# A change to a kernel

A Trainium2 kernel in raw Bass. Each change is traced through the code before it is run; then its result is given, and at the end why.

## The inputs

From the reference program:

~~~python
kernel_name = 'mk_cond_seq_d2_seqx_r2_79ede9'
~~~

The reference program's inputs, by name, type and shape:

~~~text
x: float32 [64, 128, 512]
cond_2048: float32 [64, 1024]
mask_BxSx1_fk1: float32 [64, 128, 1]
mask_BxS_ff1: float32 [64, 128]
L0_cond_ln_w: float32 [512]
L0_cond_ln_b: float32 [512]
L0_cond_Wq: float32 [512, 512]
L0_cond_bq: float32 [512]
L0_cond_Wk: float32 [512, 512]
L0_cond_bk: float32 [512]
L0_cond_Wv: float32 [512, 512]
L0_cond_bv: float32 [512]
L0_cond_W_emb: float32 [1024, 1024]
L0_cond_b_emb: float32 [1024]
L0_cond_ln2_w: float32 [512]
L0_cond_ln2_b: float32 [512]
L0_cond_W_out: float32 [512, 512]
L0_cond_b_out: float32 [512]
L1_cond_norm_w: float32 [512]
L1_cond_norm_b: float32 [512]
L1_cond_q_w: float32 [512, 512]
L1_cond_q_b: float32 [512]
L1_cond_k_w: float32 [512, 512]
L1_cond_k_b: float32 [512]
L1_cond_v_w: float32 [512, 512]
L1_cond_v_b: float32 [512]
L1_cond_emb_w: float32 [1024, 1024]
L1_cond_emb_b: float32 [1024]
L1_cond_sb_norm_w: float32 [512]
L1_cond_sb_norm_b: float32 [512]
L1_cond_out_w: float32 [512, 512]
L1_cond_out_b: float32 [512]
~~~

## The kernel

This version passes the check below. Parts that the changes do not touch are left out, as marked.

~~~python
from contextlib import ExitStack
from itertools import islice, zip_longest
import concourse.bass as bass
from concourse import mybir
F32 = mybir.dt.float32
F32R = mybir.dt.float32r
ALU = mybir.AluOpType
ACT = mybir.ActivationFunctionType
AX_X = mybir.AxisListType.X
P = 128
PAIR = 2
# ... lines 12 to 21 stand in the diff
    return pair * per + k
def f32(ap):
    return ap.bitcast(F32)
def build(nc, T, out):
    x_d, cond_d = T["x"], T["cond_2048"]
    B, S, D = x_d.shape
    TE = cond_d.shape[1]
    NP = B // PAIR
    C = D // P
    H0, H1 = 8, 16
    HC = H1 // C
    D0, D1 = D // H0, D // H1
    KE = TE // P
    assert S == P and D1 == 32 and D0 == 64 and NP > 4
    x1_d = nc.dram_tensor("x_between_layers", [B, S, D], F32).ap()
    mask_d = nc.dram_tensor("mask_parts", [2, 2, B, S], F32).ap()
    root = ExitStack()
    with root:
        def sem(name):
            return root.enter_context(nc.semaphore(name))
        def sb(ctx, name, shape, dt=F32):
            return ctx.enter_context(nc.sbuf_tensor(name, shape, dt))
        ps = [root.enter_context(nc.psum_tensor(f"bank{i}", [P, 512], F32)) for i in range(8)]
        w_hi = sb(root, "w_hi", [P, 4, C, D], F32R)
        w_lo = sb(root, "w_lo", [P, 4, C, D], F32R)
        ident = sb(root, "ident", [P, P])
        ones = sb(root, "ones", [1, P])
        bias_all = sb(root, "bias_all", [P, 3, D])
        half_gain = sb(root, "half_gain", [P, 2, C, B])
# ... lines 51 to 56 stand in the diff
        eps = sb(root, "eps", [P, 2])
        neg_half = sb(root, "neg_half", [P, 2])
        vec_rows = {}
        at = 0
# ... lines 61 to 66 left out
        n_vec = at
        def vcol(name, c):
# ... lines 69 to 74 left out
        raw1_in = [sem(f"raw1_in{n}") for n in range(4)]
        bias1_ps, stored0 = sem("bias1_ps"), sem("l0_stored")
        with ExitStack() as both:
            raw1 = [sb(both, f"raw1_{n}", [P, C, D]) for n in range(4)]
# ... lines 79 to 86 stand in the diff
                       [vcol("L1_cond_norm_b", c) for c in range(C)], stored0, B, NP, D, C, H0, D0)
            second_weights(nc, mats[1], T, sem, sb, ps, w_hi, w_lo, raw1, raw1_in, ones, bias_all, qk_bias, vec,
# ... lines 89 to 95 stand in the diff
    for c in range(C):
        last = nc.scalar.activation(w_hi[:, n, c, :], raw[n][:, c, :], ACT.Copy, scale=gain(c))
    return last
def low_part_of(nc, w_hi, w_lo, raw, n, C, gain):
    if gain is None:
        return nc.vector.tensor_tensor(w_lo[:, n], raw[n][:], f32(w_hi[:, n]), ALU.subtract)
    for c in range(C):
        last = nc.vector.scalar_tensor_tensor(w_lo[:, n, c, :], raw[n][:, c, :], gain(c), f32(w_hi[:, n, c, :]),
# ... lines 104 to 110 stand in the diff
        mask_in = sb(ctx, "mask_in", [B, 2, P])
        mask_top = sb(ctx, "mask_top", [B, 2])
        mask_hi = sb(ctx, "mask_hi", [B, 2, P], F32R)
        mask_lo = sb(ctx, "mask_lo", [B, 2, P], F32R)
        cond = sb(ctx, "cond", [B, KE * P])
        cond_tanh = sb(ctx, "cond_tanh", [B, KE * P])
# ... lines 117 to 124 left out
        shift = sb(ctx, "shift", [P, 2, C, B])
        small_in, small_in2 = sem("small_in"), sem("small_in2")
        bias_loaded = sem("bias_loaded0")
        raw_in = [sem(f"raw_in0_{n}") for n in range(4)]
        emb_in = [sem(f"emb_in{q}") for q in range(EMB_PARTS)]
        zeroed, cleared = sem("zeroed"), sem("cleared0")
        ident_ready = sem("ident_ready")
# ... lines 132 to 137 stand in the diff
        bias_all_ps = sem("bias_all_ps0")
        emb_ps, emb_copied = sem("emb_ps"), sem("emb_copied")
        emb_T_ps, emb_step = sem("emb_T_ps"), sem("emb_step")
        EMB_BANKS, EMB_T_BANKS = (4, 5), (2, 1)
        BIAS_BANKS = (3, 6, 7)
        off = vec_rows["L0_cond_ln_b"][0]
# ... lines 144 to 192 left out
        def _(act):
            act.wait_ge(small_in, 16 * len(loads))
            nc.scalar.activation(cond_tanh[:], cond[:], ACT.Tanh, scale=0.5).then_inc(tanh_ready, 1)
            act.wait_ge(vec_ps, 1)
            nc.scalar.activation(vec[:, 0:2 * C], ps[0][:, 0:2 * C], ACT.Copy).then_inc(vec_ready, 1)
            act.wait_ge(mask_ps, 1)
            nc.scalar.activation(mask_col[:], ps[1][:, 0:2 * B].rearrange("p (l b) -> p l b", l=2), ACT.Copy)
# ... lines 200 to 205 stand in the diff
                high_part(nc, w_hi, raw, n, C, gain(n)).then_inc(split, 1)
            act.wait_ge(vec_ps, 2)
            nc.scalar.activation(vec[:, 2 * C:n_vec], ps[0][:, 2 * C:n_vec], ACT.Copy).then_inc(vec_ready, 1)
            for k in range(3):
                act.wait_ge(bias_all_ps, k + 1)
                nc.scalar.activation(bias_all[:, k, :], ps[BIAS_BANKS[k]][:, :], ACT.Copy)
        @block.vector
        def _(dve):
# ... lines 214 to 217 left out
            dve.wait_ge(mask_ps, 1)
            nc.vector.tensor_scalar(mask_in[:], mask_in[:], -1.0, 1.0, ALU.mult, ALU.add).then_inc(mask_step, 1)
            dve.wait_ge(mask_step, 1)
            nc.vector.tensor_scalar(mask_in[:], mask_in[:], BIG, None, ALU.mult).then_inc(mask_step, 1)
# ... lines 222 to 246 left out
            for n, pre in enumerate((("L0_cond_b_emb", "L0_cond_ln2_w", "L0_cond_ln2_b"),
# ... lines 248 to 254 left out
                for c in range(C):
                    at = (c % 2) * P + (c // 2) * B
# ... lines 257 to 269 left out
                nc.vector.tensor_scalar(half_shift[:, n], shift[:, n], 0.5, None, ALU.mult).then_inc(emb_step, 1)
        @block.tensor
        def _(pe):
            pe.wait_ge(ident_ready, 1)
            pe.wait_ge(small_in, 16 * len(loads))
            nc.tensor.transpose(ps[0][:, 0:2 * C], vec_in[:], ident[0:2 * C, 0:2 * C]).then_inc(vec_ps, 1)
            for n in range(2):
                last = nc.tensor.transpose(ps[1][:, n * B:(n + 1) * B], mask_in[:, n, :], ident[0:B, 0:B])
            last.then_inc(mask_ps, 1)
            pe.wait_ge(cond_step, 1)
            for k in range(KE):
# ... lines 281 to 286 stand in the diff
                for c in range(C):
                    last = nc.tensor.matmul(ps[BIAS_BANKS[n]][0:1, :], vec[:, off + c:off + c + 1], raw[n][:, c, :],
                                            start=(c == 0), stop=(c == C - 1))
                last.then_inc(bias_ps, 1)
            pe.wait_ge(small_in2, 16 * len(loads2))
            rest = n_vec - 2 * C
            nc.tensor.transpose(ps[0][:, 2 * C:n_vec], vec_in2[:], ident[0:rest, 0:rest]).then_inc(vec_ps, 1)
            pe.wait_ge(cond_ready, 1)
            def emb_turned(n):
                pe.wait_ge(emb_copied, n + 1)
                for c in range(C):
                    last = nc.tensor.transpose(ps[EMB_T_BANKS[n]][:, c * P:(c + 1) * P],
                                               emb_rows[:, c * P:(c + 1) * P], ident[:])
                last.then_inc(emb_T_ps, 1)
# ... lines 301 to 306 stand in the diff
                        last = nc.tensor.matmul(ps[EMB_BANKS[q // 4]][B * t:B * t + B, at:at + DE], cond_T[:, k, :],
                                                w_emb[(q + t) % EMB_RING][:, k, :], start=(k == 0),
                                                stop=(k == KE - 1), tile_position=(0, B * t))
# ... lines 310 to 318 left out
def second_weights(nc, mats, T, sem, sb, ps, w_hi, w_lo, raw, raw_in, ones, bias_all, qk_bias, vec, vec_rows, vcol,
# ... lines 320 to 385 left out
def run(steps):
    last = None
    for last in steps:
        pass
    return last
# ... lines 391 to 393 left out
def woven(one, other, n=None):
    for _ in islice(zip_longest(one, other), n):
        pass
# ... lines 397 to 402 left out
def layer0(nc, ctx, sem, sb, ps, x_d, x1_d, xr, x_in, w_hi, w_lo, ident, bias_all, key_bias,
           half_gain, half_shift, mask_col, mask_d, eps, neg_half, next_w, next_raw, next_in, next_bias_ps,
           next_norm_b, stored, B, NP, D, C, H, DH):
    Q, K, V, O = range(4)
    BQ, BV, BO = range(3)
    HB = 2
    DV = DH + 1
    DY = P + HB
    A_BANKS = (6, 2)
    xn = sb(ctx, "xn", [P, PAIR, D])
# ... lines 413 to 437 left out
    rstd = sb(ctx, "rstd", [P, PAIR])
# ... lines 439 to 442 left out
    mask_rows = sb(ctx, "mask_rows", [P, RING, PAIR * P], F32R)
# ... lines 444 to 453 left out
        def load_masks(pair, slot):
            for n, r in enumerate((64, 96)):
                sp.dma_start(f32(mask_rows[r:r + 1, slot, :]),
                             mask_d[0, n, bass.ds(pair * PAIR, PAIR)].rearrange("b t -> (b t)").unsqueeze(0))\
                    .then_inc(s["masks_in"], 16)
        load_masks(0, 0)
        load_masks(1, 1)
        for w, dst, arrived in zip(next_w, next_raw, next_in):
# ... lines 462 to 489 left out
        def norm(pair):
            pool.wait_ge(s["var"], seq(1, pair, 1))
            inverse_root(1, mv, ve, rstd, s["var_eps"], s["rstd"], pair)
# ... lines 493 to 540 left out
        def norm(pair, slot):
            dve.wait_ge(s["rstd"], seq(1, pair, 1))
            for b in range(PAIR):
                nc.vector.tensor_scalar(xn[:, b], xr[:, slot, b], mv[:, b, 0:1], rstd[:, b:b + 1], ALU.subtract,
                                        ALU.mult).then_inc(s["xn"], 1)
        def x_low(pair, banks):
            for b in range(PAIR):
                dve.wait_ge(s["xT_hi"], seq(PAIR, pair, b + 1))
                nc.vector.tensor_tensor(xT_lo[:, :, b, :], banks[b][:, :].rearrange("p (c t) -> p c t", c=C),
                                        f32(xT_hi[:, :, b, :]), ALU.subtract).then_inc(s["xT_lo"], 1)
# ... lines 551 to 661 left out
    def _(act):
        def x_high(pair, banks):
            for b in range(PAIR):
                act.wait_ge(s["xT_ps"], seq(PAIR, pair, b + 1))
                nc.scalar.activation(xT_hi[:, :, b, :], banks[b][:, :].rearrange("p (c t) -> p c t", c=C),
                                     ACT.Copy).then_inc(s["xT_hi"], 1)
        def key_exps(i):
            for j in range(2):
                act.wait_ge(s["k_neg"], seq(2, i, j + 1))
                for c in (2 * j, 2 * j + 1):
                    for b in range(PAIR):
                        at = (c - 2 * j) * PAIR * P + b * P
                        last = nc.scalar.activation(k_exp[:, c, b, :], ps[j][:, at:at + P], ACT.Exp,
                                                    bias=k_neg[:, c, b:b + 1])
# ... lines 676 to 679 left out
        def gates(prev):
            act.wait_ge(s["gains"], seq(1, prev, 1))
            for b in range(PAIR):
                act.wait_ge(s["z_ps"], seq(PAIR, prev, b + 1))
                for c in range(C):
                    last = nc.scalar.activation(g[:, b, c, :], ps[6 + b][:, c * P:(c + 1) * P], ACT.Identity,
                                                scale=gains[:, 0, c, b:b + 1], bias=gains[:, 1, c, b:b + 1])
# ... lines 687 to 719 left out
    def _(pe):
        pe.wait_ge(s["preset"], 2)
        def x_transposed(pair):
            for b in range(PAIR):
                pe.wait_ge(s["xn"], seq(PAIR, pair, b + 1))
                for c in range(C):
                    last = nc.tensor.transpose(ps[2 + b][:, c * P:(c + 1) * P], xn[:, b, c * P:(c + 1) * P], ident[:])
                last.then_inc(s["xT_ps"], 1)
# ... lines 728 to 733 left out
        def out_rows(prev, b):
            pe.wait_ge(s["h_lo"], seq(PAIR, prev, b + 1))
            done = None
            for done in project_rows(nc, w_hi, w_lo, O, h_hi, h_lo, b, ps[b], C):
                yield
            done.then_inc(s["o_ps"], 1)
        def weights_turned(i, b):
            pe.wait_ge(s["q_exp"], seq(PAIR, i, b + 1))
            pe.wait_ge(s["v"], seq(PAIR, i, PAIR))
            for c in range(C):
                done = nc.tensor.transpose(ps[(6, 4)[b]][:, c * P:(c + 1) * P], q_exp[:, b, c * P:(c + 1) * P],
                                           ident[:])
            done.then_inc(s["q_tr"], 1)
            for c in range(C):
                done = nc.tensor.transpose(ps[(7, 5)[b]][:, c * P:(c + 1) * P], k_exp[:, c, b, :], ident[:])
            done.then_inc(s["k_tr"], 1)
        x_transposed(0)
        def body(i, first, more, last):
            pe.wait_ge(s["masks_in"], 64 if first else seq(32, i, 32))
            for f in range(C):
                dst = ps[f // 2][:, (f % 2) * PAIR * P:(f % 2 + 1) * PAIR * P]
# ... lines 755 to 758 left out
                done = run(project_features(nc, w_hi, w_lo, K, f, xT_hi, xT_lo, dst, C, False))
# ... lines 760 to 775 left out
            outputs1 = () if first else out_rows(i - 1, 1)
            run(islice(outputs1, 7))
            for b in range(PAIR):
# ... lines 779 to 782 left out
                for c in range(C):
                    for r in range(2):
                        rows = slice(DH * r, DH * r + DH)
                        done = nc.tensor.matmul(ps[A_BANKS[b]][rows, c * DV:(c + 1) * DV], k_rows[:, b, c, rows],
                                                v[:, b, 2 * c + r, :], start=True, stop=True,
                                                tile_position=(0, DH * r))
                done.then_inc(s["att_ps"], 1)
            run(outputs1)
            for b in range(PAIR):
                banks = ((4, 5), (6, 7))[b]
                pe.wait_ge(s["att"], seq(PAIR, i, b + 1))
                for c in range(C):
                    done = nc.tensor.matmul(ps[banks[c // 2]][:, (c % 2) * DY:(c % 2 + 1) * DY], qT[:, b, c, :],
                                            att[:, b, c, :], start=True, stop=True)
                done.then_inc(s["y_ps"], 1)
# ... lines 798 to 807 left out
        next_bias(0)
        z_transposed(NP - 1)
        next_bias(1)
# ... lines 811 to 817 stand in the diff
    HY = H // 2
# ... lines 819 to 832 stand in the diff
    g = sb(ctx, "g1", [P, PAIR, C, P])
    th = sb(ctx, "th1", [P, PAIR, C, P])
# ... lines 835 to 837 left out
    y_out = sb(ctx, "y_out", [P, PAIR, D])
# ... lines 839 to 844 left out
    rstd = sb(ctx, "rstd1", [P, PAIR])
    rstd_y = sb(ctx, "rstd_y1", [P, PAIR])
    gains = sb(ctx, "gains1", [P, 2, C, PAIR])
    mask_now = sb(ctx, "mask_now1", [P, PAIR])
    v_bias = sb(ctx, "v_bias1", [P, PAIR, D])
# ... lines 850 to 897 stand in the diff
                sp.wait_ge(s["stored"], seq(16 * PAIR, i - 1, 16 * PAIR))
# ... lines 899 to 904 stand in the diff
        sp.wait_ge(s["stored"], seq(16 * PAIR, NP - 1, 16 * PAIR))
    @block.gpsimd
    def _(pool):
        def end_rstd(prev, b):
            pool.wait_ge(s["y_var"], seq(PAIR, prev, b + 1))
            nc.gpsimd.tensor_tensor(ve_y[:, b:b + 1], mv_y[:, b, 1:2], eps[:, 0:1], ALU.add).then_inc(s["y_var_eps"], 1)
            pool.wait_ge(s["y_var_eps"], seq(PAIR, prev, b + 1))
            nc.gpsimd.tensor_tensor(rstd_y[:, b:b + 1], ve_y[:, b:b + 1], neg_half[:, 0:1],
                                    ALU.pow).then_inc(s["y_rstd"], 1)
        def end_gains(prev):
            nc.gpsimd.tensor_copy(gains[:, 0], half_gain[:, 1, :, bass.ds(prev * PAIR, PAIR)])
            nc.gpsimd.tensor_copy(gains[:, 1], half_shift[:, 1, :, bass.ds(prev * PAIR, PAIR)]).then_inc(s["gains"], 1)
        def norm(pair):
            pool.wait_ge(s["var"], seq(1, pair, 1))
            nc.gpsimd.tensor_tensor(ve[:], mv[:, :, 1], eps[:], ALU.add).then_inc(s["var_eps"], 1)
            pool.wait_ge(s["var_eps"], seq(1, pair, 1))
            nc.gpsimd.tensor_tensor(rstd[:], ve[:], neg_half[:], ALU.pow).then_inc(s["rstd"], 1)
        def biases(pair, slot, first):
            pool.wait_ge(s["xn"], seq(PAIR, pair, PAIR))
            if not first:
                pool.wait_ge(s["top"], seq(PAIR * C, pair - 1, PAIR * C))
# ... lines 926 to 930 left out
            nc.gpsimd.tensor_copy(mask_now[:], mask_col[:, 1, bass.ds(pair * PAIR, PAIR)]).then_inc(s["masks"], 1)
            pool.wait_ge(s["masks"], seq(1, pair, 1))
            for b in range(PAIR):
# ... lines 934 to 943 stand in the diff
                norm(i + 1)
            if not first:
# ... lines 946 to 951 stand in the diff
        end_rstd(NP - 1, 1)
    @block.vector
    def _(dve):
        def row_stats(pair, slot):
            dve.wait_ge(x_in, seq(16, pair, 16) if not isinstance(pair, int) or pair > 0 else 32)
            for b in range(PAIR):
                nc.vector.bn_stats(stats[:, b], xr[:, slot, b]).then_inc(s["stats"], 1)
# ... lines 959 to 963 left out
        def norm(pair, slot):
            dve.wait_ge(s["rstd"], seq(1, pair, 1))
            for b in range(PAIR):
                nc.vector.tensor_scalar(xn[:, b], xr[:, slot, b], mv[:, b, 0:1], rstd[:, b:b + 1], ALU.subtract,
                                        ALU.mult).then_inc(s["xn"], 1)
        def x_low(pair, b):
# ... lines 970 to 989 stand in the diff
            dve.wait_ge(s["y_ps"], seq(PAIR, prev, b + 1))
            nc.vector.reciprocal(p_sum[:, b, :].rearrange("p (c a) -> p c a", c=C),
                                 ps[banks[1]][:, 0:P].rearrange("p (a r) -> p r a", a=HC)[:, 0:C, :])\
                .then_inc(s["p_sum"], 1)
            dve.wait_ge(s["p_sum"], seq(PAIR, prev, b + 1))
# ... lines 995 to 999 left out
            nc.vector.bn_stats(stats_y[:, b], z[:, b]).then_inc(s["y_stats"], 1)
            dve.wait_ge(s["y_stats"], seq(PAIR, prev, b + 1))
            nc.vector.tensor_copy(seen[:], eps[:, 0:1])
            nc.vector.bn_aggr(mv_y[:, b], stats_y[:, b]).then_inc(s["y_var"], 1)
        def values(i, b, first):
# ... lines 1005 to 1008 left out
            nc.vector.scalar_tensor_tensor(v[:, b, :, 0:DH], ps[V_BANKS[b]][:, :].rearrange("p (h d) -> p h d", h=H),
                                           mask_now[:, b:b + 1], v_bias[:, b].rearrange("p (h d) -> p h d", h=H),
                                           ALU.mult, ALU.add).then_inc(s["v"], 1)
        def end_norm(prev, b):
            dve.wait_ge(s["y_rstd"], seq(PAIR, prev, b + 1))
            nc.vector.tensor_scalar(z[:, b], z[:, b], mv_y[:, b, 0:1], rstd_y[:, b:b + 1], ALU.subtract,
                                    ALU.mult).then_inc(s["z"], 1)
        def end_silu(prev, b):
            dve.wait_ge(s["tanh"], seq(PAIR, prev, b + 1))
            nc.vector.scalar_tensor_tensor(hs[:, b], th[:, b], 1.0, g[:, b], ALU.add, ALU.mult).then_inc(s["silu"], 1)
        def low_part(prev, b):
            dve.wait_ge(s["h_hi"], seq(PAIR, prev, b + 1))
            nc.vector.tensor_tensor(h_lo[:, :, b, :], hs[:, b], f32(h_hi[:, :, b, :]),
                                    ALU.subtract).then_inc(s["h_lo"], 1)
        def end_add(prev, slot, b):
            if isinstance(prev, int) and prev > 0:
                dve.wait_ge(s["stored"], seq(16 * PAIR, prev - 1, 16 * PAIR))
            dve.wait_ge(s["o_ps"], seq(PAIR, prev, b + 1))
# ... lines 1027 to 1032 stand in the diff
            last = nc.vector.memset(one_col[:, c, c:c + 1], 1.0)
        last.then_inc(s["preset"], 1)
        nc.vector.memset(p_sum[:], 1.0).then_inc(s["out"], PAIR)
        norm(0, 0)
# ... lines 1037 to 1076 stand in the diff
        for b in range(PAIR):
            end_outputs(NP - 1, b)
            end_norm(NP - 1, b)
        for b in range(PAIR):
            end_silu(NP - 1, b)
        for b in range(PAIR):
            low_part(NP - 1, b)
        for b in range(PAIR):
            end_add(NP - 1, (NP - 1) % RING, b)
    @block.scalar
    def _(act):
        def x_high(pair, b):
# ... lines 1089 to 1113 stand in the diff
                                 ACT.Copy).then_inc(s["yT"], 1)
            nc.scalar.activation(prob[:, b, C, :], ps[Y_BANKS[b][1]][:, 0:P], ACT.Copy).then_inc(s["yT"], 1)
        def gate(prev, b):
# ... lines 1117 to 1119 left out
            for c in range(C):
                last = nc.scalar.activation(g[:, b, c, :], ps[Z_BANKS[b]][:, c * P:(c + 1) * P], ACT.Identity,
                                            scale=gains[:, 0, c, b:b + 1], bias=gains[:, 1, c, b:b + 1])
# ... lines 1123 to 1125 left out
            nc.scalar.activation(th[:, b], g[:, b], ACT.Tanh).then_inc(s["tanh"], 1)
        def h_high(prev, b):
            act.wait_ge(s["silu"], seq(PAIR, prev, b + 1))
# ... lines 1129 to 1167 stand in the diff
        shift_out(NP - 1, 1)
        exps(NP - 1, 0)
        exps(NP - 1, 1)
# ... lines 1171 to 1173 left out
            gate(NP - 1, b)
            tanh(NP - 1, b)
        for b in range(PAIR):
# ... lines 1177 to 1193 stand in the diff
                last = nc.tensor.transpose(ps[Z_BANKS[b]][:, c * P:(c + 1) * P], z[:, b, c * P:(c + 1) * P], ident[:])
            last.then_inc(s["z_ps"], 1)
        def out_rows(prev, b):
            pe.wait_ge(s["h_lo"], seq(PAIR, prev, b + 1))
            done = None
            for done in project_rows(nc, w_hi, w_lo, O, h_hi, h_lo, b, ps[O_BANKS[b]], C):
                yield
            done.then_inc(s["o_ps"], 1)
        def projected(i, n, chunks):
            for f in chunks:
                dst = ps[QK_BANKS[n][f // 2]][:, (f % 2) * PAIR * P:(f % 2 + 1) * PAIR * P]
                done = None
                for done in project_features(nc, w_hi, w_lo, n, f, xT_hi, xT_lo, dst, C, True):
# ... lines 1207 to 1231 stand in the diff
                for a in range(HC):
                    last = nc.tensor.matmul(ps[Y_BANKS[b][0]][DH * a:DH * a + DH, c * P:(c + 1) * P],
                                            v[:, b, HC * c + a, :], prob[:, b, HC * c + a, :], start=True, stop=True,
                                            tile_position=(0, DH * a))
            last.then_inc(s["yT_ps"], 1)
            for c in range(C):
                for a in range(HC):
                    last = nc.tensor.matmul(ps[Y_BANKS[b][1]][DH * a:DH * a + DH, 0:P], one_col[:, c, :],
                                            prob[:, b, HC * c + a, :], start=(c == 0), stop=(c == C - 1),
                                            tile_position=(0, DH * a))
            last.then_inc(s["yT_ps"], 1)
        def turned(prev, b):
            for q in range(C + 1):
                if q == 0 or q == C:
                    pe.wait_ge(s["yT"], seq(2 * PAIR, prev, 2 * b + (1 if q == 0 else 2)))
                dst = ps[Y_BANKS[b][0]][:, q * P:(q + 1) * P] if q < C else ps[Y_BANKS[b][1]][:, 0:P]
                last = nc.tensor.transpose(dst, prob[:, b, q, :], ident[:])
# ... lines 1249 to 1273 stand in the diff
                if not first and f % 2 == 0:
                    pe.wait_ge(s["top"], seq(PAIR * C, i - 1, C + f // 2 + 1))
                keys = projected(i, 1, (f,))
                if not first and f == 1:
                    run(islice(keys, 4))
# ... lines 1279 to 1282 left out
            run(projected(i, 0, (0, 1)))
            if not first:
                mixed(i - 1, 0)
            run(projected(i, 0, (2,)))
# ... lines 1287 to 1313 stand in the diff
            weight_scores(NP - 1, b)
        for b in range(PAIR):
            mixed(NP - 1, b)
        for b in range(PAIR):
            run(turned(NP - 1, b))
# ... lines 1319 to 1343 left out
~~~

## The check

Each version is built for the chip and then run in the instruction-level simulator with its race detector on. The run must end, and the outputs must be finite and agree with the reference within bounds. A version can fail by a data race, a semaphore race, a deadlock, NaN or inf, wrong values, a read of memory that it has not written, or a refusal by the build. The simulator fills memory that was never written with NaN and refuses most reads of bytes that still belong to an earlier tile. The race detector takes semaphore waits and drains, with what follows from them, as order. Queue order serves between TensorE's matmuls and transposes, except in the row-tile case below; on another engine it does not order a compute instruction's write after an earlier compute instruction's read, whatever the distance. It also counts as data races, when nothing orders them, two engines on one PSUM bank and 32-partition quadrant, reads included; two matmuls from different row tiles of one tiling mode into one bank and quadrant; and two Pool instructions in which different Q7 cores both read or both write the same 16 partitions, the cores being counted from each operand's start partition. A wait on an engine's compute instruction covers its earlier compute instructions. Most reads of SBUF or PSUM bytes last written under another tensor's name are refused, padding included.

## Change 1, to the kernel above

~~~diff
--- before.py
+++ after.py
@@ -12,10 +12,6 @@
 RING = 3
 BIG = -1000000.0
 EPS = 1e-5
-ROW_MASK = 96
-ROW_SHIFT = 98
-K_SCORE = 98
-K_SHIFTED = 99
 def load_rows(sp, x, xr, pair, slot, arrived):
     sp.dma_start(xr[:, slot], x[bass.ds(pair * PAIR, PAIR)].rearrange("b t d -> t b d")).then_inc(arrived, 16)
 def seq(per, pair, k):
@@ -51,6 +47,7 @@
         half_shift = sb(root, "half_shift", [P, 2, C, B])
         vec = sb(root, "vec", [P, 64])
         mask_col = sb(root, "mask_col", [P, 2, B])
+        mask_off = sb(root, "mask_off", [P, B])
         qk_bias = sb(root, "qk_bias", [P, 2, C])
         xr = sb(root, "xr", [P, RING, PAIR, D])
         x_in = [sem("l0_x_in"), sem("l1_x_in")]
@@ -79,8 +76,8 @@
             with ExitStack() as ctx:
                 key_bias = sb(ctx, "key_bias", [P, D], F32R)
                 setup(nc, mats[0], T, sem, sb, ps, ident, ones, w_hi, w_lo, bias_all, key_bias, half_gain,
-                      half_shift, vec, vec_rows, n_vec, vcol, mask_col, mask_d, eps, neg_half, x_d, xr, x_in[0],
-                      raw1, B, D, C, KE)
+                      half_shift, vec, vec_rows, n_vec, vcol, mask_col, mask_off, mask_d, eps, neg_half, x_d, xr,
+                      x_in[0], raw1, B, D, C, KE)
                 layer0(nc, ctx, sem, sb, ps, x_d, x1_d, xr, x_in[0], w_hi, w_lo, ident, bias_all, key_bias,
                        half_gain, half_shift, mask_col, mask_d, eps, neg_half,
                        [T[w] for w, _ in mats[1]], raw1, raw1_in, bias1_ps,
@@ -89,7 +86,7 @@
                            vec_rows, vcol, x1_d, xr, x_in[1], bias1_ps, stored0, B, D, C)
         with ExitStack() as ctx:
             layer1(nc, ctx, sem, sb, ps, x1_d, out, xr, x_in[1], w_hi, w_lo, ident, bias_all, qk_bias,
-                   half_gain, half_shift, mask_col, mask_d, eps, neg_half, B, NP, D, C, HC, H1, D1)
+                   half_gain, half_shift, mask_col, mask_off, mask_d, eps, neg_half, B, NP, D, C, HC, H1, D1)
 def high_part(nc, w_hi, raw, n, C, gain):
     if gain is None:
         return nc.scalar.activation(w_hi[:, n], raw[n][:], ACT.Copy)
@@ -104,7 +101,8 @@
                                               ALU.mult, ALU.subtract)
     return last
 def setup(nc, mats, T, sem, sb, ps, ident, ones, w_hi, w_lo, bias_all, key_bias, half_gain, half_shift,
-          vec, vec_rows, n_vec, vcol, mask_col, mask_d, eps, neg_half, x_d, xr, x_in, emb_room, B, D, C, KE):
+          vec, vec_rows, n_vec, vcol, mask_col, mask_off, mask_d, eps, neg_half, x_d, xr, x_in, emb_room, B, D, C,
+          KE):
     with ExitStack() as ctx:
         vec_in = sb(ctx, "vec_in", [2 * C, P])
         vec_in2 = sb(ctx, "vec_in2", [n_vec - 2 * C, P])
@@ -132,6 +130,7 @@
         consts_ready = sem("consts_ready")
         vec_ps, vec_ready = sem("vec_ps"), sem("vec_ready")
         mask_ps, mask_step, mask_out = sem("mask_ps"), sem("mask_step"), sem("mask_out")
+        mask_off_ready = sem("mask_off_ready")
         tanh_ready, cond_step = sem("tanh_ready"), sem("cond_step")
         cond_ps, cond_ready = sem("cond_ps"), sem("cond_ready")
         bias_ps, bias_step, split = sem("bias_ps0"), sem("bias_step0"), sem("split0")
@@ -200,6 +199,8 @@
             act.wait_ge(cond_ps, 1)
             nc.scalar.activation(cond_T[:], ps[2][:, 0:KE * B].rearrange("p (k b) -> p k b", k=KE),
                                  ACT.Copy, scale=0.5).then_inc(cond_ready, 1)
+            act.wait_ge(mask_ps, 2)
+            nc.scalar.activation(mask_off[:], ps[EMB_BANKS[1]][:, 0:B], ACT.Copy).then_inc(mask_off_ready, 1)
             act.wait_ge(vec_ready, 1)
             for n in range(4):
                 act.wait_ge(raw_in[n], 16)
@@ -281,6 +282,8 @@
                 last = nc.tensor.transpose(ps[2][:, k * B:(k + 1) * B], cond_tanh[:, k * P:(k + 1) * P],
                                            ident[0:B, 0:B])
             last.then_inc(cond_ps, 1)
+            pe.wait_ge(mask_step, 4)
+            nc.tensor.transpose(ps[EMB_BANKS[1]][:, 0:B], mask_in[:, 1, :], ident[0:B, 0:B]).then_inc(mask_ps, 1)
             pe.wait_ge(vec_ready, 1)
             for n in range(3):
                 pe.wait_ge(raw_in[n], 16)
@@ -301,6 +304,8 @@
             for q in range(0, EMB_PARTS, 2):
                 for t in range(2):
                     pe.wait_ge(emb_in[q + t], 16)
+                if q == 4:
+                    pe.wait_ge(mask_off_ready, 1)
                 at = (q % 4) // 2 * DE
                 for k in range(KE):
                     for t in range(2):
@@ -811,7 +816,7 @@
         for b in range(PAIR):
             run(out_rows(NP - 1, b))
 def layer1(nc, ctx, sem, sb, ps, x1_d, out, xr, x_in, w_hi, w_lo, ident, bias_all, qk_bias,
-           half_gain, half_shift, mask_col, mask_d, eps, neg_half, B, NP, D, C, HC, H, DH):
+           half_gain, half_shift, mask_col, mask_off, mask_d, eps, neg_half, B, NP, D, C, HC, H, DH):
     Q, K, V, O = range(4)
     BV, BO = 1, 2
     HB = 512 // P
@@ -819,14 +824,15 @@
     xn = sb(ctx, "xn1", [P, PAIR, D])
     xT_hi = sb(ctx, "xT_hi1", [P, C, PAIR, P], F32R)
     xT_lo = sb(ctx, "xT_lo1", [P, C, PAIR, P], F32R)
-    parts = sb(ctx, "parts", [P, 4, C, PAIR, P], F32R)
-    Q_LO, Q_HI, K_HI, K_LO = range(4)
-    HI, LO = (Q_HI, K_HI), (Q_LO, K_LO)
-    stack = sb(ctx, "stack", [P, 2, HC, C, PAIR, P], F32R)
+    qk = sb(ctx, "qk", [P, 2, C, PAIR, P])
+    mask_rows = sb(ctx, "mask_rows1", [P, PAIR * P], F32R)
+    mask_add = sb(ctx, "mask_add", [P, PAIR])
+    one_rows = sb(ctx, "one_rows", [P, P], F32R)
+    chunk_of = sb(ctx, "chunk_of", [P, DH])
     v = sb(ctx, "v1", [P, PAIR, H, DH])
     one_col = sb(ctx, "one_col", [P, C, DH])
-    top = sb(ctx, "top", [P, PAIR, H])
-    top_T = sb(ctx, "top_T", [H, PAIR, P], F32R)
+    top = sb(ctx, "top", [P, PAIR, P])
+    top_T = sb(ctx, "top_T", [P, PAIR, C, P], F32R)
     prob = sb(ctx, "prob", [P, PAIR, H, P])
     p_sum = sb(ctx, "p_sum", [P, PAIR, H])
     z = sb(ctx, "z1", [P, PAIR, D])
@@ -850,48 +856,31 @@
     seen = sb(ctx, "seen1", [P, 1])
     s = {n: sem("l1_" + n) for n in (
         "preset", "rows_preset", "stats", "var", "var_eps", "rstd", "xn", "xT_ps", "xT_hi", "xT_lo", "masks", "v_bias", "x_biased",
-        "qk_ps", "qk_hi", "qk_lo", "stack", "v_ps", "v", "s_ps", "top", "top_ps", "top_T",
-        "shift0", "shift1", "w_ps", "prob", "yT_ps", "yT", "y_ps", "p_sum", "y", "y_stats", "y_var", "y_var_eps", "y_rstd", "z",
+        "qk_ps", "k", "q", "masks_in", "mask_add", "v_ps", "v", "s_ps", "top", "top_ps", "top_T", "w_ps", "prob", "yT_ps", "yT", "y_ps", "p_sum", "y", "y_stats", "y_var", "y_var_eps", "y_rstd", "z",
         "z_ps", "gains", "g", "tanh", "silu", "h_hi", "h_lo", "o_ps", "out", "stored")}
-    STACK_DMAS = HC * 6 + 1
     QK_BANKS = ((0, 1), (2, 3))
     W_BANKS = (4, 5, 6, 7)
     Y_BANKS = ((4, 5), (6, 7))
-    V_BANKS = (2, 3)
+    V_BANKS = (4, 6)
     S_BANKS = (0, 1, 2, 3)
     S_ORDER = ((0, 1, 2, 3), (2, 3, 0, 1))
-    Z_BANKS = (4, 5)
-    O_BANKS = (4, 5)
+    Z_BANKS = (5, 4)
+    O_BANKS = (5, 4)
     X_BANKS = (7, 6)
-    T_BANKS = (7, 6)
-    Z_AFTER = 11
+    T_BANKS = (7, 0)
     block = ctx.enter_context(nc.Block())
     @block.sync
     def _(sp):
-        sp.wait_ge(s["rows_preset"], 1)
-        def restack(i, first):
-            if not first:
-                sp.wait_ge(s["w_ps"], seq(PAIR * C, i - 1, PAIR * C))
-            sp.dma_start(f32(stack[ROW_MASK:ROW_MASK + 2, 1]).rearrange("r a c b t -> r (a c) (b t)"),
-                         mask_d[1, :, bass.ds(i * PAIR, PAIR)].rearrange("r b t -> r (b t)").unsqueeze(1)
-                         .broadcast_to([2, H, PAIR * P])).then_inc(s["stack"], 16)
-            def rows(side, part, r):
-                for a in range(HC):
-                    sp.dma_start(f32(stack[DH * r:DH * r + DH, side, a]),
-                                 f32(parts[DH * a:DH * a + DH, part])).then_inc(s["stack"], 16)
-            sp.wait_ge(s["qk_hi"], seq(2 * C, i, C))
-            rows(1, K_HI, 0)
-            rows(1, K_HI, 1)
-            sp.wait_ge(s["qk_lo"], seq(2 * C, i, C))
-            rows(1, K_LO, 2)
-            sp.wait_ge(s["qk_hi"], seq(2 * C, i, 2 * C))
-            rows(0, Q_HI, 0)
-            rows(0, Q_HI, 2)
+        def load_masks(pair):
+            for a in range(HC):
+                sp.dma_start(f32(mask_rows[DH * a:DH * a + 2, :]),
+                             mask_d[1, :, bass.ds(pair * PAIR, PAIR)].rearrange("r b t -> r (b t)"))\
+                    .then_inc(s["masks_in"], 16)
         def store(prev, b):
             sp.wait_ge(s["out"], seq(PAIR, prev + 1, b + 1))
             sp.dma_start(out[prev * PAIR + b], y_out[:, b]).then_inc(s["stored"], 16)
+        load_masks(0)
         def body(i, first, more, last):
-            restack(i, first)
             if not first:
                 store(i - 1, 0)
                 store(i - 1, 1)
@@ -899,6 +888,10 @@
             if more:
                 sp.wait_ge(x_in, seq(16, i, 32))
                 load_rows(sp, x1_d, xr, i + 2, (i + 2) % RING, x_in)
+            if not last:
+                sp.wait_ge(s["s_ps"], seq(PAIR * C, i, PAIR * C))
+                sp.wait_ge(s["masks_in"], seq(16 * HC, i, 16 * HC))
+                load_masks(i + 1)
         bodies(sp, NP, body)
         store(NP - 1, 0)
         store(NP - 1, 1)
@@ -934,10 +927,12 @@
                 last = nc.gpsimd.tensor_tensor(v_bias[:, b], bias_all[:, BV, :],
                                                mask_now[:, b:b + 1].broadcast_to([P, D]), ALU.mult)
             last.then_inc(s["v_bias"], 1)
+        def mask_column(pair, first):
+            if not first:
+                pool.wait_ge(s["prob"], seq(PAIR * C, pair - 1, PAIR * C))
+            nc.gpsimd.tensor_copy(mask_add[:], mask_off[:, bass.ds(pair * PAIR, PAIR)]).then_inc(s["mask_add"], 1)
+        nc.gpsimd.memset(f32(one_rows[:]), 1.0).then_inc(s["rows_preset"], 1)
         norm(0)
-        pool.wait_ge(s["rstd"], 1)
-        nc.gpsimd.memset(f32(stack[ROW_MASK:ROW_MASK + 3]), 1.0).then_inc(s["rows_preset"], 1)
-        pool.wait_ge(s["rows_preset"], 1)
         def body(i, first, more, last):
             biases(i, i % RING, first)
             if not last:
@@ -946,6 +941,7 @@
                 end_rstd(i - 1, 0)
                 end_gains(i - 1)
                 end_rstd(i - 1, 1)
+            mask_column(i, first)
         bodies(pool, NP, body)
         end_rstd(NP - 1, 0)
         end_gains(NP - 1)
@@ -970,20 +966,23 @@
             dve.wait_ge(s["xT_hi"], seq(PAIR, pair, b + 1))
             nc.vector.tensor_tensor(xT_lo[:, :, b, :], ps[X_BANKS[b]][:, :].rearrange("p (c t) -> p c t", c=C),
                                     f32(xT_hi[:, :, b, :]), ALU.subtract).then_inc(s["xT_lo"], 1)
-        def qk_low(i, n, chunks):
-            for c in chunks:
+        def keys_out(i, first):
+            if not first:
+                dve.wait_ge(s["w_ps"], seq(PAIR * C, i - 1, PAIR * C))
+            for c in range(C):
                 if c % 2 == 0:
-                    dve.wait_ge(s["qk_hi"], seq(2 * C, i, (1 - n) * C + c + 2))
+                    dve.wait_ge(s["qk_ps"], seq(C, i, c // 2 + 1))
                 at = (c % 2) * PAIR * P
-                nc.vector.scalar_tensor_tensor(
-                    parts[:, LO[n], c].rearrange("p b t -> p (b t)"), ps[QK_BANKS[n][c // 2]][:, at:at + PAIR * P],
-                    qk_bias[:, n, c:c + 1], f32(parts[:, HI[n], c]).rearrange("p b t -> p (b t)"), ALU.add,
-                    ALU.subtract).then_inc(s["qk_lo"], 1)
+                done = nc.vector.tensor_scalar(qk[:, K, c].rearrange("p b t -> p (b t)"),
+                                               ps[QK_BANKS[K][c // 2]][:, at:at + PAIR * P], qk_bias[:, K, c:c + 1],
+                                               None, ALU.add)
+                if c % 2:
+                    done.then_inc(s["k"], 1)
         def maxima(i, b, banks):
-            for j in banks:
-                dve.wait_ge(s["s_ps"], seq(PAIR * C, i, b * C + S_ORDER[b].index(j) + 1))
-                nc.vector.tensor_reduce(top[:, b, :].rearrange("p (a c) -> p a c", c=C)[:, :, j],
-                                        ps[S_BANKS[j]][:, :].rearrange("p (h t) -> p h t", h=HB), AX_X, ALU.max,
+            for a in banks:
+                dve.wait_ge(s["s_ps"], seq(PAIR * C, i, b * C + S_ORDER[b].index(a) + 1))
+                nc.vector.tensor_reduce(top[:, b, DH * a:DH * a + C],
+                                        ps[S_BANKS[a]][:, :].rearrange("p (c t) -> p c t", c=C), AX_X, ALU.max,
                                         negate=True).then_inc(s["top"], 1)
         def end_outputs(prev, b):
             banks = Y_BANKS[b]
@@ -1027,6 +1026,8 @@
             dve.wait_ge(s["x_biased"], seq(1, prev, 1))
             nc.vector.tensor_tensor(y_out[:, b], ps[O_BANKS[b]][:, :], xr[:, slot, b], ALU.add).then_inc(s["out"], 1)
         row_stats(0, 0)
+        nc.vector.memset(top[:], 0.0)
+        nc.vector.reduce_sum(chunk_of[:], ident[:].rearrange("p (a r) -> p r a", a=HC), AX_X)
         nc.vector.memset(one_col[:], 0.0).then_inc(s["preset"], 1)
         dve.wait_ge(s["preset"], 1)
         for c in range(C):
@@ -1037,40 +1038,35 @@
         x_low(0, 0)
         x_low(0, 1)
         def body(i, first, more, last):
-            qk_low(i, 1, range(C))
             if not last:
                 row_stats(i + 1, (i + 1) % RING)
-            qk_low(i, 0, (0, 1))
+                norm(i + 1, (i + 1) % RING)
+            keys_out(i, first)
             if not first:
                 end_outputs(i - 1, 0)
-            qk_low(i, 0, (2, 3))
-            if not last:
-                norm(i + 1, (i + 1) % RING)
-            if not first:
                 end_norm(i - 1, 0)
                 end_outputs(i - 1, 1)
             values(i, 0, first)
-            if not first:
+            maxima(i, 0, (0,))
+            if not first:
+                end_silu(i - 1, 0)
                 end_norm(i - 1, 1)
-                end_silu(i - 1, 0)
+            maxima(i, 0, (1,))
+            if not first:
                 low_part(i - 1, 0)
             values(i, 1, first)
-            maxima(i, 0, (0,))
+            maxima(i, 0, (2, 3))
             if not first:
                 end_silu(i - 1, 1)
-            maxima(i, 0, (1,))
+            if not last:
+                x_low(i + 1, 0)
             if not first:
                 low_part(i - 1, 1)
-            maxima(i, 0, (2,))
-            if not last:
-                x_low(i + 1, 0)
-            maxima(i, 0, (3,))
-            if not first:
                 end_add(i - 1, (i - 1) % RING, 0)
-            maxima(i, 1, (2,))
+            maxima(i, 1, (2, 3))
             if not last:
                 x_low(i + 1, 1)
-            maxima(i, 1, (3, 0, 1))
+            maxima(i, 1, (0, 1))
             if not first:
                 end_add(i - 1, (i - 1) % RING, 1)
         bodies(dve, NP, body)
@@ -1089,25 +1085,24 @@
             act.wait_ge(s["xT_ps"], seq(PAIR, pair, b + 1))
             nc.scalar.activation(xT_hi[:, :, b, :], ps[X_BANKS[b]][:, :].rearrange("p (c t) -> p c t", c=C),
                                  ACT.Copy).then_inc(s["xT_hi"], 1)
-        def qk_high(i, n, chunks):
+        def queries_out(i, chunks):
             for c in chunks:
                 if c % 2 == 0:
-                    act.wait_ge(s["qk_ps"], seq(C, i, (1 - n) * 2 + c // 2 + 1))
+                    act.wait_ge(s["qk_ps"], seq(C, i, 2 + c // 2 + 1))
                 at = (c % 2) * PAIR * P
-                nc.scalar.activation(parts[:, HI[n], c].rearrange("p b t -> p (b t)"),
-                                     ps[QK_BANKS[n][c // 2]][:, at:at + PAIR * P], ACT.Identity,
-                                     bias=qk_bias[:, n, c:c + 1]).then_inc(s["qk_hi"], 1)
-        def query_low_rows(i):
-            act.wait_ge(s["qk_lo"], seq(2 * C, i, 2 * C))
+                done = nc.scalar.activation(qk[:, Q, c].rearrange("p b t -> p (b t)"),
+                                            ps[QK_BANKS[Q][c // 2]][:, at:at + PAIR * P], ACT.Identity,
+                                            bias=qk_bias[:, Q, c:c + 1])
+                if c % 2:
+                    done.then_inc(s["q"], 1)
+        def exps(prev, b):
+            if b == 0:
+                act.wait_ge(s["mask_add"], seq(1, prev, 1))
             for a in range(HC):
-                act.dma_start(f32(stack[DH:2 * DH, 0, a]),
-                              f32(parts[DH * a:DH * a + DH, Q_LO])).then_inc(s["stack"], 16)
-        def exps(prev, b):
-            for j in range(C):
-                act.wait_ge(s["w_ps"], seq(PAIR * C, prev, b * C + j + 1))
-                nc.scalar.activation(prob[:, b, HB * j:HB * j + HB, :],
-                                     ps[W_BANKS[j]][:, :].rearrange("p (h t) -> p h t", h=HB),
-                                     ACT.Exp).then_inc(s["prob"], 1)
+                act.wait_ge(s["w_ps"], seq(PAIR * C, prev, b * C + a + 1))
+                nc.scalar.activation(prob[:, b].rearrange("p (c a) t -> p c a t", c=C)[:, :, a, :],
+                                     ps[W_BANKS[a]][:, :].rearrange("p (c t) -> p c t", c=C),
+                                     ACT.Exp, bias=mask_add[:, b:b + 1]).then_inc(s["prob"], 1)
         def copy_yT(prev, b):
             act.wait_ge(s["yT_ps"], seq(2 * PAIR, prev, 2 * b + 2))
             nc.scalar.activation(prob[:, b, 0:C, :].rearrange("p h t -> p (h t)"), ps[Y_BANKS[b][0]][:, :],
@@ -1129,39 +1124,34 @@
             nc.scalar.activation(h_hi[:, :, b, :], hs[:, b], ACT.Copy).then_inc(s["h_hi"], 1)
         def shift_out(i, b):
             act.wait_ge(s["top_ps"], seq(PAIR, i, b + 1))
-            nc.scalar.activation(top_T[:, b, :], ps[T_BANKS[b]][0:H, 0:P], ACT.Copy).then_inc(s["top_T"], 1)
-            act.wait_ge(s["top_T"], seq(PAIR, i, b + 1))
-            act.dma_start(f32(stack[ROW_SHIFT:ROW_SHIFT + 1, 0, :, :, b, :]).rearrange("o a c t -> o (a c) t"),
-                          f32(top_T[:, b, :])).then_inc(s[f"shift{b}"], 16)
+            for c in range(C):
+                done = nc.scalar.activation(top_T[:, b, c, :], ps[T_BANKS[b]][:, 0:P], ACT.Copy,
+                                            scale=chunk_of[:, c:c + 1])
+            done.then_inc(s["top_T"], 1)
+        act.wait_ge(s["preset"], 1)
         x_high(0, 0)
         x_high(0, 1)
         def body(i, first, more, last):
             if not first:
                 shift_out(i - 1, 1)
-            qk_high(i, 1, (0, 1))
-            if not first:
                 exps(i - 1, 0)
-            qk_high(i, 1, (2, 3))
-            if not first:
                 exps(i - 1, 1)
-            qk_high(i, 0, (0, 1))
+            queries_out(i, (0, 1))
             if not first:
                 copy_yT(i - 1, 0)
-            qk_high(i, 0, (2, 3))
+            queries_out(i, (2, 3))
             if not first:
                 copy_yT(i - 1, 1)
-            query_low_rows(i)
-            if not first:
                 gate(i - 1, 0)
                 tanh(i - 1, 0)
-            if not first:
                 h_high(i - 1, 0)
-            if not first:
                 gate(i - 1, 1)
                 tanh(i - 1, 1)
+            if not last:
+                x_high(i + 1, 0)
+            if not first:
                 h_high(i - 1, 1)
             if not last:
-                x_high(i + 1, 0)
                 x_high(i + 1, 1)
             shift_out(i, 0)
         bodies(act, NP, body)
@@ -1177,17 +1167,11 @@
             h_high(NP - 1, b)
     @block.tensor
     def _(pe):
-        def x_transposed(pair, first):
-            for b in range(PAIR):
-                pe.wait_ge(s["xn"], seq(PAIR, pair, b + 1))
-                if not first:
-                    pe.wait_ge(s["y"], seq(PAIR, pair - 2, PAIR))
-                for c in range(C):
-                    last = nc.tensor.transpose(ps[X_BANKS[b]][:, c * P:(c + 1) * P], xn[:, b, c * P:(c + 1) * P],
-                                               ident[:])
-                    if c == C - 1:
-                        last.then_inc(s["xT_ps"], 1)
-                    yield
+        def x_transposed(pair, b):
+            pe.wait_ge(s["xn"], seq(PAIR, pair, b + 1))
+            for c in range(C):
+                last = nc.tensor.transpose(ps[X_BANKS[b]][:, c * P:(c + 1) * P], xn[:, b, c * P:(c + 1) * P], ident[:])
+            last.then_inc(s["xT_ps"], 1)
         def z_transposed(prev, b):
             pe.wait_ge(s["z"], seq(PAIR, prev, b + 1))
             for c in range(C):
@@ -1207,25 +1191,34 @@
                     yield
                 if f % 2:
                     done.then_inc(s["qk_ps"], 1)
-        def value_rows(i, b):
-            pe.wait_ge(s["qk_lo"], seq(2 * C, i, 2 * (b + 1)))
+        def value_rows(i, b, first):
+            if not first:
+                pe.wait_ge(s["y"], seq(PAIR, i - 1, b + 1))
             done = None
             for done in project_rows(nc, w_hi, w_lo, V, xT_hi, xT_lo, b, ps[V_BANKS[b]], C):
                 yield
             done.then_inc(s["v_ps"], 1)
+        def heads(dst, weights, moving, b, order, signal):
+            for c in range(C):
+                for a in order:
+                    rows = slice(DH * a, DH * a + DH)
+                    last = nc.tensor.matmul(ps[dst[a]][:, c * P:(c + 1) * P], qk[rows, weights, c, b, :],
+                                            qk[rows, moving, c, b, :], start=False, stop=(c == C - 1),
+                                            tile_position=(DH * a, 0))
+                    if c == C - 1:
+                        last.then_inc(signal, 1)
         def weight_scores(prev, b):
-            pe.wait_ge(s[f"shift{b}"], seq(16, prev, 16))
-            for j in range(C):
-                if b == 0 and j < 2:
-                    pe.wait_ge(s["out"], seq(PAIR, prev, j + 1))
-                if b == 0 and j == 2:
-                    pe.wait_ge(s["top_T"], seq(PAIR, prev, PAIR))
-                if b == 1:
-                    pe.wait_ge(s["prob"], seq(PAIR * C, prev, j + 1))
-                for a in range(HC):
-                    last = nc.tensor.matmul(ps[W_BANKS[j]][:, a * P:(a + 1) * P], stack[0:K_SHIFTED, 1, a, j, b, :],
-                                            stack[0:K_SHIFTED, 0, a, j, b, :], start=True, stop=True)
-                last.then_inc(s["w_ps"], 1)
+            pe.wait_ge(s["top_T"], seq(PAIR, prev, b + 1))
+            if b == 0:
+                pe.wait_ge(s["out"], seq(PAIR, prev, PAIR))
+            else:
+                pe.wait_ge(s["prob"], seq(PAIR * C, prev, C))
+            for a in range(HC):
+                rows = slice(DH * a, DH * a + C)
+                nc.tensor.matmul(ps[W_BANKS[a]][:, :], one_rows[rows, :],
+                                 top_T[rows, b].rearrange("p c t -> p (c t)"), start=True, stop=False,
+                                 tile_position=(DH * a, 0))
+            heads(W_BANKS, K, Q, b, range(HC), s["w_ps"])
         def mixed(prev, b):
             pe.wait_ge(s["prob"], seq(PAIR * C, prev, C + 2 * (b + 1)))
             for c in range(C):
@@ -1249,25 +1242,25 @@
                 if q == C:
                     last.then_inc(s["y_ps"], 1)
                 yield
-        def scores(i, b, banks):
+        def scores(i, b, first):
             if b == 0:
-                pe.wait_ge(s["stack"], seq(16 * STACK_DMAS, i, 16 * STACK_DMAS))
-            for j in banks:
-                if b == 0 and j >= 2:
-                    pe.wait_ge(s["v"], seq(PAIR, i, j - 1))
-                if b == 1:
-                    pe.wait_ge(s["top"], seq(PAIR * C, i, j + 1))
-                for a in range(HC):
-                    last = nc.tensor.matmul(ps[S_BANKS[j]][:, a * P:(a + 1) * P], stack[0:K_SCORE, 0, a, j, b, :],
-                                            stack[0:K_SCORE, 1, a, j, b, :], start=True, stop=True)
-                    if a == HC - 1:
-                        last.then_inc(s["s_ps"], 1)
-                    if a % 2:
-                        yield
+                pe.wait_ge(s["masks_in"], seq(16 * HC, i, 16 * HC))
+                pe.wait_ge(s["q"], seq(2, i, 2))
+                pe.wait_ge(s["k"], seq(2, i, 2))
+            else:
+                pe.wait_ge(s["top"], seq(PAIR * C, i, C))
+            for a in S_ORDER[b]:
+                rows = slice(DH * a, DH * a + 2)
+                nc.tensor.matmul(ps[S_BANKS[a]][:, :], one_rows[rows, :],
+                                 mask_rows[rows, b * P:(b + 1) * P].unsqueeze(1).broadcast_to([2, C, P]),
+                                 start=True, stop=False, tile_position=(DH * a, 0))
+            heads(S_BANKS, Q, K, b, S_ORDER[b], s["s_ps"])
         def shift_row(i, b):
             pe.wait_ge(s["top"], seq(PAIR * C, i, C * (b + 1)))
-            nc.tensor.transpose(ps[T_BANKS[b]][0:H, 0:P], top[:, b, :], ident[:]).then_inc(s["top_ps"], 1)
-        run(x_transposed(0, True))
+            nc.tensor.transpose(ps[T_BANKS[b]][:, 0:P], top[:, b, :], ident[:]).then_inc(s["top_ps"], 1)
+        for b in range(PAIR):
+            x_transposed(0, b)
+        pe.wait_ge(s["rows_preset"], 1)
         def body(i, first, more, last):
             pe.wait_ge(s["xT_lo"], seq(PAIR, i, PAIR))
             for f in range(C):
@@ -1287,27 +1280,32 @@
             woven(projected(i, 0, (3,)), () if first else turned(i - 1, 0))
             if not first:
                 mixed(i - 1, 1)
-            values0 = value_rows(i, 0)
+            values0 = value_rows(i, 0, first)
             run(islice(values0, 4))
             woven(values0, () if first else turned(i - 1, 1))
             if not first:
                 z_transposed(i - 1, 0)
-            values1 = value_rows(i, 1)
-            run(islice(values1, 4))
-            woven(values1, () if last else x_transposed(i + 1, first))
+            scores(i, 0, first)
+            run(value_rows(i, 1, first))
             if first:
                 pe.wait_ge(s["preset"], 2)
-            outputs0, scores0 = () if first else out_rows(i - 1, 0), scores(i, 0, S_ORDER[0])
+            pe.wait_ge(s["v"], seq(PAIR, i, 1))
             if not first:
                 z_transposed(i - 1, 1)
-            run(islice(scores0, 4))
-            woven(outputs0, scores0)
-            outputs1, scores1 = () if first else out_rows(i - 1, 1), scores(i, 1, S_ORDER[1])
-            woven(outputs1, scores1, 6)
+            if not last:
+                x_transposed(i + 1, 0)
+            if not first:
+                run(out_rows(i - 1, 0))
+            if not last:
+                pe.wait_ge(s["v"], seq(PAIR, i, PAIR))
+                x_transposed(i + 1, 1)
+            scores(i, 1, first)
+            outputs1 = () if first else out_rows(i - 1, 1)
+            run(islice(outputs1, 6))
             if not last:
                 pe.wait_ge(s["xT_lo"], seq(PAIR, i + 1, 1))
             shift_row(i, 0)
-            woven(outputs1, scores1)
+            run(outputs1)
         bodies(pe, NP, body)
         shift_row(NP - 1, 1)
         for b in range(PAIR):
~~~

### Trace

1. The diff in order:
- Constants ROW_MASK, ROW_SHIFT, K_SCORE and K_SHIFTED are removed.
- `mask_off` [P, B] is added at root and passed to setup and layer1.
- Setup: semaphore `mask_off_ready`; ACT copies `ps[5][:, 0:B]`; PE transposes `mask_in[:, 1, :]` after `mask_step` 4; the emb loop waits at q == 4.
- layer1 buffers: `parts` and `stack` go; `qk`, `mask_rows`, `mask_add`, `one_rows`, `chunk_of` come; `top` and `top_T` are reshaped.
- Banks: V (4,6), Z (5,4), O (5,4), T (7,0).
- SP: restack gives way to `load_masks`.
- Pool: memset of `one_rows`, and `mask_column`.
- DVE: `keys_out`, new `maxima` layout, new body order.
- ACT: `queries_out`, `exps` with bias, `shift_out` with scale.
- PE: `heads`, `scores`, `weight_scores` in row tiles, new order.

2. Setup, bank 5. Could the emb matmul overwrite the transpose before ACT reads it? Bank 5 is `EMB_BANKS[q // 4]` for q from 4, and `if q == 4: pe.wait_ge(mask_off_ready, 1)` precedes it. ACT waits `mask_ps` 2, incremented only by PE in order. What `mask_step` 4 stands for lies in left-out lines; two increments are printed and the rest are not, so nothing is concluded against it. `mask_off` is read by Pool in a later block.

3. Presets. Who writes `top` outside the columns that `maxima` fills? `memset(top[:], 0.0)` precedes the `preset` increment. `chunk_of[p, r]` sums `ident[p, 32a + r]`, hence 1 where p % 32 == r. ACT waits `preset` 1 before `shift_out`, and that wait covers the reduce too. PE waits `rows_preset` 1 for `one_rows`.

4. Arithmetic. `maxima` writes -max of head 4c+a into `top[:, b, 32a+c]`. Transposed, it sits on partition 32a+c. `shift_out` keeps it in chunk c only where p % 32 == c. `one_rows[32a:32a+4]` times `top_T` sums four rows, three of them zero, giving -max(c,a) in columns c*128 onward. F32R rounding of the shift cancels in the division by the sum. `exps` writes `[:, :, a, :]`, head 4c+a, matching `mixed`. Keys are on partitions in W, so the `mask_add` bias per key partition is right. In S the keys are columns, and the two mask rows are added there.

5. Row tiles. Do two row tiles meet in one bank? `heads` and both opening matmuls send tile 32a only to `S_BANKS[a]` = a or `W_BANKS[a]` = 4+a. The opening matmul has start=True over 512 columns and 128 partitions, so every later start=False adds. Tiles of 2, 4 or 32 rows start at 0/32/64/96. Both operands are F32R in the openers and both F32 in `heads`. Each tile's last matmul carries its own increment; the Trainium skill's TensorE page states that matmuls complete in program order, so the thresholds b*4+k identify banks.

6. Banks 0-3, trip i. K goes to banks 2 and 3 after `top(i-1)` counts 5 and 6, which are banks 2 and 3 by S_ORDER[1]. `shift_row(i-1,1)` waits top 8 and writes bank 0. Does Q projection overwrite bank 0 before ACT reads it? `weight_scores(i-1,1)` waits `top_T` 2(i-1)+2. Its call is in the left-out lines 1279-1282, but `mixed(i-1,0)` waits prob 6, which needs that call, and the printed lines between show only Q chunks 0 and 1 and `mixed`; the call therefore precedes them. `scores(i,0)` waits k 2 and q 2, both readers of banks 0-3. `scores(i,1)` waits top 4.

7. Banks 4 and 5. `weight_scores(0,0)` waits out 2, already met by the `p_sum` preset; is V(0,0) in bank 4 read? PE waited `v` seq(2,0,1) in body 0, without a condition on first. Trip i: `value_rows(i,0)` waits y for b=0, after the Y read of bank 4; Z0 goes to 5 after z, whose DVE predecessor read bank 5; Z1 goes to 4 after v 1; O0 goes to 5 and O1 to 4 after h_lo, downstream of each gate. `mixed` b=0 waits prob 6: banks 4 and 5 were read by b=1 exps.

8. Banks 6 and 7. V1 goes to 6 after y 2. X0 goes to 7: the same y wait closes the Y read. X1 goes to 6 after v PAIR. `shift_row(i,0)` goes to 7 after `xT_lo(i+1,1)`. On the last trip there is no X, and y 2 covers bank 7; `weight_scores(NP-1,0)` waits `out`, which covers the earlier `values` read of bank 6.

9. Buffer reuse. `qk[K]` is rewritten after w_ps(i-1) 8; `qk[Q]` after `exps(i-1,1)` waited 8. `top_T` b=0 is rewritten after exps waited w_ps; b=1 likewise, one trip later. `top` is rewritten after the w_ps wait, which follows both shift rows. `mask_rows` is reloaded after s_ps 8 and masks_in 64(i+1). `mask_add` is rewritten after prob(i-1) 8. `xn` and `mv` at i+1 are rewritten after x_low(i), which waited ACT, PE and so norm(i). `xT_hi` is rewritten after xT_ps, behind both value_rows(i).

10. Deadlock, middle trip. DVE norm(i+1) needs Pool norm, behind biases(i), which on printed lines needs xn(i) and top(i-1). keys_out needs w_ps(i-1), which needs exps(i-1,0) and mask_add(i-1), written in Pool's previous body. PE then Q, mixed, turned, V0, Z0, scores0, V1. DVE values0, maxima a=0, silu0, norm1, a=1, low0 meets ACT gate0, tanh0, h_high0. PE Z1, X0, O0; ACT gate1, tanh1, x_high0, h_high1; DVE values1, silu1, x_low0, low1, add0. PE X1, scores1, O1 part, shift0, O1. No cycle appears. SP: load_masks(i+1) waits only scores(i), and the PE needs it in the next body. Last trip: the load is skipped.

11. Removed waits: PE's y(pair-2) is replaced by y in value_rows; qk_lo before V is needless with V off banks 2 and 3. Space: `parts` 16 KiB and `stack` 32 KiB go; about 8 + 4 + 3 KiB come.

12. Weighing: no printed line gives a fault. The riskiest access is T bank 0 against the Q projection, closed by the `top_T` wait in `weight_scores(i-1,1)`. Residual doubt lies in the unseen `mask_step` increments and the row-tile increments. The forecast is a pass.

Verdict before the run: it passes the check (chance of passing: 77 in 100).

### Result

The version passed the check. It also gave the right result on a Trainium2 chip.

## Why change 1 passed

A near version failed with a data race:

~~~text
PsumBankConflict: PSUM bank conflict (core 0): PE WRITE(bank1) and the earlier Activation READ(bank1) both use PSUM bank 1, partitions 0-31, and nothing orders them: the earlier instruction is Activation instruction #3 and engine PE is only synchronized with Activation instructions through #1.
Prior Instruction I-114 : ACT Activation wait:S[mask_ps]>=1 out=[dt.float32@mask_col_set:[[128, 128], [1, 128]]] in=[dt.float32@bank1_set:[[512, 128], [1, 128]], 0, 1, 0] func=ActivationFunctionType.Copy 
[cut]
~~~

From that version to this one:

~~~diff
--- before.py
+++ after.py
@@ -201,5 +201,5 @@
                                  ACT.Copy, scale=0.5).then_inc(cond_ready, 1)
             act.wait_ge(mask_ps, 2)
-            nc.scalar.activation(mask_off[:], ps[1][:, 2 * B:3 * B], ACT.Copy).then_inc(mask_off_ready, 1)
+            nc.scalar.activation(mask_off[:], ps[EMB_BANKS[1]][:, 0:B], ACT.Copy).then_inc(mask_off_ready, 1)
             act.wait_ge(vec_ready, 1)
             for n in range(4):
@@ -284,5 +284,5 @@
             last.then_inc(cond_ps, 1)
             pe.wait_ge(mask_step, 4)
-            nc.tensor.transpose(ps[1][:, 2 * B:3 * B], mask_in[:, 1, :], ident[0:B, 0:B]).then_inc(mask_ps, 1)
+            nc.tensor.transpose(ps[EMB_BANKS[1]][:, 0:B], mask_in[:, 1, :], ident[0:B, 0:B]).then_inc(mask_ps, 1)
             pe.wait_ge(vec_ready, 1)
             for n in range(3):
@@ -298,6 +298,4 @@
             def emb_turned(n):
                 pe.wait_ge(emb_copied, n + 1)
-                if n == 1:
-                    pe.wait_ge(mask_off_ready, 1)
                 for c in range(C):
                     last = nc.tensor.transpose(ps[EMB_T_BANKS[n]][:, c * P:(c + 1) * P],
@@ -307,4 +305,6 @@
                 for t in range(2):
                     pe.wait_ge(emb_in[q + t], 16)
+                if q == 4:
+                    pe.wait_ge(mask_off_ready, 1)
                 at = (q % 4) // 2 * DE
                 for k in range(KE):
~~~

The place that could break most easily is the setup block, where PE makes a third mask transpose. In the near version it wrote `ps[1][:, 2 * B:3 * B]`, while ACT copies `mask_col` from columns 0 to 2B of the same bank. The columns are disjoint, but the message counts the pair per bank and partitions 0-31. ACT's printed order is tanh, `vec` copy, `mask_col` copy, so the last is #3. PE is synchronized through #1, the tanh. Its wait `pe.wait_ge(mask_step, 4)` follows the mask arithmetic, which the printed part puts on DVE, and orders nothing after ACT #3. The message is cut and its printed part gives no PE instruction id, but the third transpose is the likely writer, since `emb_turned(1)` waited for `mask_off_ready`.

Here the transpose writes `ps[EMB_BANKS[1]]`, bank 5, which no printed earlier setup instruction reads or writes. ACT reads it after `mask_ps` 2. The embedding matmuls reach bank 5 first at q == 4, and `pe.wait_ge(mask_off_ready, 1)` there keeps them behind that read. Bank 5 without this wait was not run.

The rule comes from the message and from the Trainium skill's PSUM page: two engines on one bank and 32-partition quadrant must be ordered, whatever the columns.

The trace in hindsight. Step 2 decided it only in part: it closed the later side, the embedding matmul against ACT's read, but never asked which engine might still be reading the bank when the transpose writes. Step 12 named bank 0 as the riskiest place instead. Step 10 is false in "waits only scores(i)": the code also has `sp.wait_ge(s["masks_in"], seq(16 * HC, i, 16 * HC))`, 64(i+1), as step 9 itself says; the absence of a cycle is unaffected. Steps 2 and 6 touched left-out lines: the `mask_step` increments, and the place of `weight_scores(i-1,1)`, which step 6 deduced from printed waits. The pass settles the doubts on `mask_step` 4 and on the row-tile increments in the simulator, and the chip run gave the right result.

To carry over. When a change adds a PE write to a PSUM bank that another engine reads at other columns, check that a PE wait covers that earlier read, as well as the wait that guards the bank's next writer.
